# A fourth feature looked up through the matrix engine, gather slots and pairing rebuilt around it, per-tile output stores, and a compressed last tile

A Trainium2 kernel in raw Bass, reviewed for correctness before it was run.

## The reference

~~~python
import numpy as np
import jax
import jax.numpy as jnp
def _softmax(x, axis=-1):
    return jax.nn.softmax(x, axis=axis)
def _gelu(x):
    return jax.nn.gelu(x, approximate=True)
def _silu(x):
    return jax.nn.silu(x)
def _sigmoid(x):
    return jax.nn.sigmoid(x)
def _layernorm(x, axis=-1, eps=1e-05):
    m = jnp.mean(x, axis=axis, keepdims=True)
    v = jnp.var(x, axis=axis, keepdims=True)
    return (x - m) / jnp.sqrt(v + eps)
def _scatter_add(tgt, idx, src, axis=0):
    return tgt.at[idx].add(src)
def _segment_sum(src, seg, n):
    return jax.ops.segment_sum(src, seg, n)
kernel_name = 'mk_dlrm_tower_d1_rec_r8_ae9551'
def setup_inputs(seed: int=0):
    np.random.seed(seed)
    _w = jnp.asarray
    def _rec_inputs():
        import jax
        import jax.numpy as jnp
        _tk = jax.random.key(seed)
        dense_ctx = jax.random.normal(jax.random.fold_in(_tk, 190), (2048, 16), jnp.float32)
        ids = jnp.stack([jax.random.randint(jax.random.fold_in(_tk, 200 + f), (2048,), 0, v, jnp.int32) for f, v in enumerate([12500, 1000, 1250, 12500, 1250, 1250, 1000, 12500, 12500, 1250, 1250, 1250, 1250, 1250, 1250, 1250, 1250, 12500, 1000, 1250, 12500, 12500, 1250, 1000, 1000, 1000, 1250, 1250, 1000, 1250, 1250, 1000])], axis=1)
        tbl_0 = 0.05 * jax.random.normal(jax.random.fold_in(_tk, 500 + 0), (12500, 256), jnp.float32)
        tbl_1 = 0.05 * jax.random.normal(jax.random.fold_in(_tk, 500 + 1), (1000, 256), jnp.float32)
        tbl_2 = 0.05 * jax.random.normal(jax.random.fold_in(_tk, 500 + 2), (1250, 256), jnp.float32)
        tbl_3 = 0.05 * jax.random.normal(jax.random.fold_in(_tk, 500 + 3), (12500, 256), jnp.float32)
        tbl_4 = 0.05 * jax.random.normal(jax.random.fold_in(_tk, 500 + 4), (1250, 256), jnp.float32)
        tbl_5 = 0.05 * jax.random.normal(jax.random.fold_in(_tk, 500 + 5), (1250, 256), jnp.float32)
        tbl_6 = 0.05 * jax.random.normal(jax.random.fold_in(_tk, 500 + 6), (1000, 256), jnp.float32)
        tbl_7 = 0.05 * jax.random.normal(jax.random.fold_in(_tk, 500 + 7), (12500, 256), jnp.float32)
        tbl_8 = 0.05 * jax.random.normal(jax.random.fold_in(_tk, 500 + 8), (12500, 256), jnp.float32)
        tbl_9 = 0.05 * jax.random.normal(jax.random.fold_in(_tk, 500 + 9), (1250, 256), jnp.float32)
        tbl_10 = 0.05 * jax.random.normal(jax.random.fold_in(_tk, 500 + 10), (1250, 256), jnp.float32)
        tbl_11 = 0.05 * jax.random.normal(jax.random.fold_in(_tk, 500 + 11), (1250, 256), jnp.float32)
        tbl_12 = 0.05 * jax.random.normal(jax.random.fold_in(_tk, 500 + 12), (1250, 256), jnp.float32)
        tbl_13 = 0.05 * jax.random.normal(jax.random.fold_in(_tk, 500 + 13), (1250, 256), jnp.float32)
        tbl_14 = 0.05 * jax.random.normal(jax.random.fold_in(_tk, 500 + 14), (1250, 256), jnp.float32)
        tbl_15 = 0.05 * jax.random.normal(jax.random.fold_in(_tk, 500 + 15), (1250, 256), jnp.float32)
        tbl_16 = 0.05 * jax.random.normal(jax.random.fold_in(_tk, 500 + 16), (1250, 256), jnp.float32)
        tbl_17 = 0.05 * jax.random.normal(jax.random.fold_in(_tk, 500 + 17), (12500, 256), jnp.float32)
        tbl_18 = 0.05 * jax.random.normal(jax.random.fold_in(_tk, 500 + 18), (1000, 256), jnp.float32)
        tbl_19 = 0.05 * jax.random.normal(jax.random.fold_in(_tk, 500 + 19), (1250, 256), jnp.float32)
        tbl_20 = 0.05 * jax.random.normal(jax.random.fold_in(_tk, 500 + 20), (12500, 256), jnp.float32)
        tbl_21 = 0.05 * jax.random.normal(jax.random.fold_in(_tk, 500 + 21), (12500, 256), jnp.float32)
        tbl_22 = 0.05 * jax.random.normal(jax.random.fold_in(_tk, 500 + 22), (1250, 256), jnp.float32)
        tbl_23 = 0.05 * jax.random.normal(jax.random.fold_in(_tk, 500 + 23), (1000, 256), jnp.float32)
        tbl_24 = 0.05 * jax.random.normal(jax.random.fold_in(_tk, 500 + 24), (1000, 256), jnp.float32)
        tbl_25 = 0.05 * jax.random.normal(jax.random.fold_in(_tk, 500 + 25), (1000, 256), jnp.float32)
        tbl_26 = 0.05 * jax.random.normal(jax.random.fold_in(_tk, 500 + 26), (1250, 256), jnp.float32)
        tbl_27 = 0.05 * jax.random.normal(jax.random.fold_in(_tk, 500 + 27), (1250, 256), jnp.float32)
        tbl_28 = 0.05 * jax.random.normal(jax.random.fold_in(_tk, 500 + 28), (1000, 256), jnp.float32)
        tbl_29 = 0.05 * jax.random.normal(jax.random.fold_in(_tk, 500 + 29), (1250, 256), jnp.float32)
        tbl_30 = 0.05 * jax.random.normal(jax.random.fold_in(_tk, 500 + 30), (1250, 256), jnp.float32)
        tbl_31 = 0.05 * jax.random.normal(jax.random.fold_in(_tk, 500 + 31), (1000, 256), jnp.float32)
        _rk = jax.random.fold_in(_tk, 7)
        W_top1 = 0.0441942 * jax.random.normal(jax.random.fold_in(_tk, 801), (512, 512), jnp.float32)
        W_top2 = 0.0441942 * jax.random.normal(jax.random.fold_in(_tk, 802), (512, 256), jnp.float32)
        W_top3 = 0.0625 * jax.random.normal(jax.random.fold_in(_tk, 803), (256, 1), jnp.float32)
        b_top1 = jnp.zeros((512,), jnp.float32)
        b_top2 = jnp.zeros((256,), jnp.float32)
        return (dense_ctx, ids, tbl_0, tbl_1, tbl_2, tbl_3, tbl_4, tbl_5, tbl_6, tbl_7, tbl_8, tbl_9, tbl_10, tbl_11, tbl_12, tbl_13, tbl_14, tbl_15, tbl_16, tbl_17, tbl_18, tbl_19, tbl_20, tbl_21, tbl_22, tbl_23, tbl_24, tbl_25, tbl_26, tbl_27, tbl_28, tbl_29, tbl_30, tbl_31, W_top1, b_top1, W_top2, b_top2, W_top3)
    dense_ctx, ids, tbl_0, tbl_1, tbl_2, tbl_3, tbl_4, tbl_5, tbl_6, tbl_7, tbl_8, tbl_9, tbl_10, tbl_11, tbl_12, tbl_13, tbl_14, tbl_15, tbl_16, tbl_17, tbl_18, tbl_19, tbl_20, tbl_21, tbl_22, tbl_23, tbl_24, tbl_25, tbl_26, tbl_27, tbl_28, tbl_29, tbl_30, tbl_31, W_top1, b_top1, W_top2, b_top2, W_top3 = _rec_inputs()
    def _L0_rec_setup():
        import jax, jax.numpy as jnp
        import numpy as np
        B, N, D = (1024, 32, 256)
        key = jax.random.key(seed)
        x = jax.random.normal(key, (B, N, D), dtype=jnp.float32)
        return {'x': x}
    _L0_rec_all = _L0_rec_setup()
    _L0_rec_in = {k: v for k, v in _L0_rec_all.items() if k in ()}
    del _L0_rec_all
    return {'dense_ctx': dense_ctx, 'ids': ids, 'tbl_0': tbl_0, 'tbl_1': tbl_1, 'tbl_2': tbl_2, 'tbl_3': tbl_3, 'tbl_4': tbl_4, 'tbl_5': tbl_5, 'tbl_6': tbl_6, 'tbl_7': tbl_7, 'tbl_8': tbl_8, 'tbl_9': tbl_9, 'tbl_10': tbl_10, 'tbl_11': tbl_11, 'tbl_12': tbl_12, 'tbl_13': tbl_13, 'tbl_14': tbl_14, 'tbl_15': tbl_15, 'tbl_16': tbl_16, 'tbl_17': tbl_17, 'tbl_18': tbl_18, 'tbl_19': tbl_19, 'tbl_20': tbl_20, 'tbl_21': tbl_21, 'tbl_22': tbl_22, 'tbl_23': tbl_23, 'tbl_24': tbl_24, 'tbl_25': tbl_25, 'tbl_26': tbl_26, 'tbl_27': tbl_27, 'tbl_28': tbl_28, 'tbl_29': tbl_29, 'tbl_30': tbl_30, 'tbl_31': tbl_31, 'W_top1': W_top1, 'b_top1': b_top1, 'W_top2': W_top2, 'b_top2': b_top2, 'W_top3': W_top3}
def reference(dense_ctx, ids, tbl_0, tbl_1, tbl_2, tbl_3, tbl_4, tbl_5, tbl_6, tbl_7, tbl_8, tbl_9, tbl_10, tbl_11, tbl_12, tbl_13, tbl_14, tbl_15, tbl_16, tbl_17, tbl_18, tbl_19, tbl_20, tbl_21, tbl_22, tbl_23, tbl_24, tbl_25, tbl_26, tbl_27, tbl_28, tbl_29, tbl_30, tbl_31, W_top1, b_top1, W_top2, b_top2, W_top3):
    import jax
    import jax.numpy as jnp
    def _L0_rec_ref(x):
        import jax, jax.numpy as jnp
        import numpy as np
        B, N, D = (1024, 32, 256)
        b, n, d = x.shape
        iu, ju = jnp.triu_indices(n, k=1)
        dots = jnp.einsum('bnd,bmd->bnm', x, x)
        return dots[:, iu, ju]
    e = jnp.stack([tbl_0[ids[:, 0]], tbl_1[ids[:, 1]], tbl_2[ids[:, 2]], tbl_3[ids[:, 3]], tbl_4[ids[:, 4]], tbl_5[ids[:, 5]], tbl_6[ids[:, 6]], tbl_7[ids[:, 7]], tbl_8[ids[:, 8]], tbl_9[ids[:, 9]], tbl_10[ids[:, 10]], tbl_11[ids[:, 11]], tbl_12[ids[:, 12]], tbl_13[ids[:, 13]], tbl_14[ids[:, 14]], tbl_15[ids[:, 15]], tbl_16[ids[:, 16]], tbl_17[ids[:, 17]], tbl_18[ids[:, 18]], tbl_19[ids[:, 19]], tbl_20[ids[:, 20]], tbl_21[ids[:, 21]], tbl_22[ids[:, 22]], tbl_23[ids[:, 23]], tbl_24[ids[:, 24]], tbl_25[ids[:, 25]], tbl_26[ids[:, 26]], tbl_27[ids[:, 27]], tbl_28[ids[:, 28]], tbl_29[ids[:, 29]], tbl_30[ids[:, 30]], tbl_31[ids[:, 31]]], axis=1)
    z = _L0_rec_ref(e)
    z = z.reshape(z.shape[0], -1)
    h = jnp.concatenate([z, dense_ctx], axis=1)
    h = jnp.maximum(h @ W_top1 + b_top1, 0.0)
    h = jnp.maximum(h @ W_top2 + b_top2, 0.0)
    y = h @ W_top3
    return y
_drawn_inputs = setup_inputs
def setup_inputs(seed=0):
    import zlib
    import numpy as np
    out = dict(_drawn_inputs(seed))
    spreads = {'b_top1': (0.0, 0.1), 'b_top2': (0.0, 0.1)}
    factors = {}
    for name, (base, spread) in spreads.items():
        noise = np.random.default_rng([zlib.crc32(name.encode()), seed]).standard_normal(out[name].shape)
        drawn = base * np.exp(spread * noise) if base else spread * noise
        out[name] = jnp.asarray(drawn.astype(out[name].dtype))
    for name, factor in factors.items():
        out[name] = (out[name] * factor).astype(out[name].dtype)
    return out
~~~

## The kernel before

This version passed the check below.

~~~python
from contextlib import ExitStack
import concourse.bass as bass
from concourse import mybir
P = 128
F32 = mybir.dt.float32
F32R = mybir.dt.float32r
U32 = mybir.dt.uint32
ALU = mybir.AluOpType
ACT = mybir.ActivationFunctionType
N_FEAT = 32
DEPTH = 256
HALVES = DEPTH // P
N_DENSE = 16
QUADS = P // 4
GROUP = 4
GROUPS = QUADS // GROUP
PAIRS = N_FEAT // 2
SLOTS = 8
LOOKED = (1, 6, 18)
N_LOOK = len(LOOKED)
ROW_TILES = 8
K_TILES = 5
LATE = 24 * 16
CORNERS = LATE + 8 * 16
CORNER = 8 * 8
def pair_rows():
    def row(m, i):
        return i * (2 * N_FEAT - i - 1) // 2 + (m - i - 1) if i < m else -1
    rows = [row(m, i) for m in range(8, 32) for i in range(16)]
    rows += [row(m, i) for m in range(24, 32) for i in range(16, 32)]
    for corner in (0, 16):
        rows += [row(corner + m, corner + i) for m in range(8) for i in range(8)]
    n_pairs = N_FEAT * (N_FEAT - 1) // 2
    for c in range(N_DENSE):
        rows[CORNERS + CORNER * (c // 8) + c % 8] = n_pairs + c
    assert sorted(r for r in rows if r >= 0) == list(range(n_pairs + N_DENSE))
    return rows
def build(nc, ids, ids_looked, dense, tables, w1, b1, w2, b2, w3, y):
    batch = dense.shape[0]
    TILES = batch // P
    H1, H2 = w1.shape[2], w2.shape[1]
    M1, M2 = H1 // P, H2 // P
    ROWS = tables[LOOKED[0]].shape[0] // ROW_TILES
    assert all(tables[f].shape[0] == ROWS * ROW_TILES and ROWS <= P for f in LOOKED)
    with ExitStack() as ctx:
        def sb(name, shape, dt=F32):
            return ctx.enter_context(nc.sbuf_tensor(name, shape, dt))
        def ps(name, shape):
            return ctx.enter_context(nc.psum_tensor(name, shape, F32))
        def sem(name):
            return ctx.enter_context(nc.semaphore(name))
        ids_sb = [sb(f"ids_sb{k}", [P, N_FEAT], U32) for k in range(2)]
        X = sb("X", [P, N_FEAT, DEPTH])
        XT = [sb(f"XT{k}", [P, HALVES, P, N_FEAT]) for k in range(2)]
        table_hi = [sb(f"table_hi{n}", [P, ROW_TILES, DEPTH], F32R) for n in range(N_LOOK)]
        table_lo = [sb(f"table_lo{n}", [P, ROW_TILES, DEPTH], F32R) for n in range(N_LOOK)]
        stage = XT[1][:, :, :, :].rearrange("p h b f -> p (h b f)")[:, 0:N_LOOK * ROW_TILES * DEPTH].rearrange(
            "p (n r d) -> p n r d", n=N_LOOK, r=ROW_TILES)
        row_of = sb("row_of", [P, ROW_TILES])
        ids_all = [sb(f"ids_all{k}", [P, N_LOOK, P], mybir.dt.int32) for k in range(2)]
        onehot = [sb(f"onehot{k}", [P, ROW_TILES, P], F32R) for k in range(2)]
        Z = sb("Z", [P, N_FEAT, QUADS])
        T = sb("T", [P, N_FEAT, N_FEAT])
        C = sb("C", [P, K_TILES * P])
        TT = sb("TT", [P, K_TILES, P])
        h1 = sb("h1", [P, M1, P])
        h2 = sb("h2", [P, M2, P])
        y_sb = sb("y_sb", [1, batch])
        dense_sb = sb("dense_sb", [P, TILES, N_DENSE])
        w1_sb = sb("w1_sb", [P, K_TILES, H1])
        w2_sb = sb("w2_sb", [P, M1, H2])
        w3_sb = sb("w3_sb", [P, M2])
        b1_sb = sb("b1_sb", [P, M1])
        b2_sb = sb("b2_sb", [P, M2])
        ident = sb("ident", [P, P])
        xt_ps = [ps(f"xt_ps{k}", [P, 2, HALVES, P]) for k in range(2)]
        dots_ps = [ps(f"dots_ps{k}", [P, GROUP, P]) for k in range(2)]
        look_ps = [ps(f"look_ps{k}", [P, 2, DEPTH]) for k in range(2)]
        bank_a = ps("bank_a", [P, 4, P])
        bank_b = ps("bank_b", [P, 4, P])
        banks = [bank_a, bank_b]
        tables_landed = [sem(f"tables_landed{n}") for n in range(N_LOOK)]
        hi_ready = sem("hi_ready")
        lo_ready = sem("lo_ready")
        row_of_ready = sem("row_of_ready")
        ids_all_landed = [sem(f"ids_all_landed{k}") for k in range(2)]
        onehot_ready = sem("onehot_ready")
        looked_up = sem("looked_up")
        x_by_act = sem("x_by_act")
        ids_landed = [sem(f"ids_landed{k}") for k in range(2)]
        gathered = [sem(f"gathered{f}") for f in range(N_FEAT)]
        dense_landed = sem("dense_landed")
        w1_landed = sem("w1_landed")
        w2_landed = sem("w2_landed")
        small_landed = sem("small_landed")
        ident_zeroed = sem("ident_zeroed")
        ident_ready = sem("ident_ready")
        ids_waited = sem("ids_waited")
        slots_waited = sem("slots_waited")
        turned = sem("turned")
        xt_by_dve = sem("xt_by_dve")
        xt_by_act = sem("xt_by_act")
        dots_done = sem("dots_done")
        z_by_dve = sem("z_by_dve")
        z_by_act = sem("z_by_act")
        z_turned = sem("z_turned")
        c_by_act = sem("c_by_act")
        c_turned = sem("c_turned")
        banks_free = sem("banks_free")
        tt_by_dve = sem("tt_by_dve")
        tt_by_act = sem("tt_by_act")
        h1_summed = sem("h1_summed")
        h1_ready = sem("h1_ready")
        h2_summed = sem("h2_summed")
        h2_ready = sem("h2_ready")
        y_summed = sem("y_summed")
        y_stored = sem("y_stored")
        y_q = y_sb[:, :].rearrange("o (t q j) -> o t j q", q=QUADS, j=4)
        ids_rows = ids_looked.rearrange("(o n) (t b) -> t o n b", o=1, b=P).broadcast_to([TILES, P, N_LOOK, P])
        ids_tiles = ids.bitcast(U32).rearrange("(t p) f -> t p f", p=P)
        block = ctx.enter_context(nc.Block())
        @block.sync
        def _(sp):
            def load_ids(t, k):
                sp.dma_start(ids_sb[k][:, :], ids_tiles[t]).then_inc(ids_landed[k], 16)
                sp.dma_start(ids_all[k][:, :, :], ids_rows[t]).then_inc(ids_all_landed[k], 16)
            for t in range(2):
                load_ids(t, t)
            for n, f in enumerate(LOOKED):
                sp.dma_start(stage[0:ROWS, n], tables[f].rearrange("(r p) d -> p r d", p=ROWS)
                             ).then_inc(tables_landed[n], 16)
            dense_q = dense.rearrange("(t q j) c -> j q t c", j=4, q=QUADS)
            for j in range(4):
                sp.dma_start(dense_sb[32 * j:32 * j + 32, :, :], dense_q[j]).then_inc(dense_landed, 16)
            sp.dma_start(w1_sb[:, :, :], w1.rearrange("k p n -> p k n")).then_inc(w1_landed, 16)
            sp.dma_start(w2_sb[:, :, :], w2.rearrange("(k p) n -> p k n", p=P)).then_inc(w2_landed, 16)
            sp.dma_start(b1_sb[:, :], b1).then_inc(small_landed, 16)
            sp.dma_start(b2_sb[:, :], b2).then_inc(small_landed, 16)
            sp.dma_start(w3_sb[:, :], w3).then_inc(small_landed, 16)
            with sp.Fori(1, TILES // 2) as i:
                for k in range(2):
                    sp.wait_ge(turned, PAIRS * (2 * i + k - 1))
                    load_ids(2 * i + k, k)
            sp.wait_ge(banks_free, TILES + 1)
            sp.dma_start(y.rearrange("b o -> o b"), y_sb[:, :]).then_inc(y_stored, 16)
            sp.wait_ge(y_stored, 16)
        @block.gpsimd
        def _(pool):
            def gather_tile(t, k, first=False):
                pool.wait_ge(ids_landed[k], 8 * (t - k) + 16)
                pool.sem_inc(ids_waited, 1)
                for f in range(N_FEAT):
                    if not first and f % SLOTS == 0:
                        pool.wait_ge(turned, PAIRS * (t - 1) + (f + SLOTS) // 2)
                        pool.sem_inc(slots_waited, 1)
                    if f in LOOKED:
                        continue
                    pool.indirect_dma_start(
                        X[:, f, :], None, tables[f], bass.IndirectOffsetOnAxis(ids_sb[k][:, f:f + 1], 0)
                    ).then_inc(gathered[f], 16)
            pool.memset(ident[:, :], 0.0).then_inc(ident_zeroed, 1)
            pool.wait_ge(ident_zeroed, 1)
            pool.affine_select(out=ident[:, :], in_=ident[:, :], compare_op=ALU.not_equal, fill=1.0,
                               base=0, pattern=[[-1, P]], channel_multiplier=1).then_inc(ident_ready, 1)
            pool.iota(row_of[:, :], pattern=[[ROWS, ROW_TILES]], base=0, channel_multiplier=1,
                      allow_small_or_imprecise_dtypes=True).then_inc(row_of_ready, 1)
            gather_tile(0, 0, first=True)
            with pool.Fori(1, TILES // 2) as i:
                gather_tile(2 * i - 1, 1)
                gather_tile(2 * i, 0)
            gather_tile(TILES - 1, 1)
        @block.tensor
        def _(pe):
            def turn_pair(t, pair, first=False):
                if not (first and pair < 2):
                    pe.wait_ge((xt_by_dve, xt_by_act)[pair % 2], PAIRS // 2 * t + pair // 2)
                for e in range(2):
                    f = 2 * pair + e
                    if f in LOOKED:
                        pe.wait_ge(x_by_act, N_LOOK * t + LOOKED.index(f) + 1)
                    else:
                        pe.wait_ge(gathered[f], 16 * (t + 1))
                    for h in range(HALVES):
                        last = pe.transpose(xt_ps[pair % 2][:, e, h, :], X[:, f, h * P:(h + 1) * P], ident[:, :])
                last.then_inc(turned, 1)
            def look_up(t, k, n):
                at = N_LOOK * t + n
                b = (k + n) % 2
                pe.wait_ge(onehot_ready, at + 1)
                if not (k == 0 and n < 2 and type(t) is int and t == 0):
                    pe.wait_ge(x_by_act, at - 1)
                parts = [(part, r) for part in (table_hi[n], table_lo[n]) for r in range(ROW_TILES)]
                for part, r in parts:
                    last = pe.matmul(look_ps[b][:, 0, :], onehot[b][0:ROWS, r, :], part[0:ROWS, r, :],
                                     start=(part, r) == parts[0], stop=(part, r) == parts[-1])
                last.then_inc(looked_up, 1)
            def dots_group(u, k, g, first=False):
                if g == 0:
                    pe.wait_ge(xt_by_dve, PAIRS // 2 * (u + 1))
                    pe.wait_ge(xt_by_act, PAIRS // 2 * (u + 1))
                if not (first and g < 2):
                    pe.wait_ge(z_by_dve, GROUPS * u + g - 1)
                    pe.wait_ge(z_by_act, GROUPS * u + g - 1)
                for quad in range(GROUP):
                    for h in range(HALVES):
                        for c in range(2):
                            b = 4 * (GROUP * g + quad) + 2 * c
                            rows = XT[k][:, h, b:b + 2, :].rearrange("p j f -> p (j f)")
                            lanes = slice(64 * c, 64 * c + 64)
                            last = pe.matmul(dots_ps[g % 2][lanes, quad, lanes], rows, rows,
                                             start=(h == 0), stop=(h == HALVES - 1))
                last.then_inc(dots_done, 1)
            def turn_c(u):
                pe.wait_ge(c_by_act, u + 2)
                pe.wait_ge(banks_free, u + 1)
                for n in range(K_TILES):
                    out = bank_a[:, n, :] if n < 4 else bank_b[:, 0, :]
                    last = pe.transpose(out, C[:, n * P:(n + 1) * P], ident[:, :])
                last.then_inc(c_turned, 1)
            def layer1(u, chunks):
                for m in chunks:
                    if m == 0:
                        pe.wait_ge(tt_by_dve, u + 1)
                        pe.wait_ge(tt_by_act, u + 1)
                    if m >= 2:
                        pe.wait_ge(h1_ready, M1 * u + m - 1)
                    for k in range(K_TILES):
                        last = pe.matmul(banks[m % 2][:, m, :], w1_sb[:, k, m * P:(m + 1) * P], TT[:, k, :],
                                         start=(k == 0), stop=(k == K_TILES - 1))
                    last.then_inc(h1_summed, 1)
            def layer2(u):
                pe.wait_ge(h1_ready, M1 * (u + 1))
                for m in range(M2):
                    for k in range(M1):
                        last = pe.matmul(banks[m % 2][:, m, :], w2_sb[:, k, m * P:(m + 1) * P], h1[:, k, :],
                                         start=(k == 0), stop=(k == M1 - 1))
                    last.then_inc(h2_summed, 1)
            def layer3(u):
                pe.wait_ge(h2_ready, M2 * (u + 1))
                for k in range(M2):
                    last = pe.matmul(bank_a[0:1, 3, :], w3_sb[:, k:k + 1], h2[:, k, :],
                                     start=(k == 0), stop=(k == M2 - 1))
                last.then_inc(y_summed, 1)
            def layers_after(pair, u):
                if pair == 4:
                    turn_c(u)
                if pair in (6, 7, 8, 9):
                    layer1(u, [pair - 6])
                if pair == 12:
                    layer2(u)
                if pair == 14:
                    layer3(u)
            def tile_step(t, k, dots=True, layered=True, look=True):
                for pair in range(PAIRS):
                    turn_pair(t, pair, not dots)
                    if dots and pair % 2 == 1:
                        dots_group(t - 1, 1 - k, pair // 2, not layered)
                    if layered:
                        layers_after(pair, t - 2)
                    if look and pair in (3, 7, 11):
                        look_up(t + 1, 1 - k, pair // 4)
            pe.sem_inc(c_turned, 1)
            pe.wait_ge(ident_ready, 1)
            pe.wait_ge(lo_ready, N_LOOK)
            pe.wait_ge(hi_ready, N_LOOK)
            for n in range(N_LOOK):
                look_up(0, 0, n)
            tile_step(0, 0, dots=False, layered=False)
            tile_step(1, 1, layered=False)
            pe.wait_ge(w1_landed, 16)
            pe.wait_ge(w2_landed, 16)
            pe.wait_ge(small_landed, 48)
            with pe.Fori(1, TILES // 2 - 1) as i:
                tile_step(2 * i, 0)
                tile_step(2 * i + 1, 1)
            tile_step(TILES - 2, 0)
            tile_step(TILES - 1, 1, look=False)
            for pair in range(PAIRS):
                if pair % 2 == 1:
                    dots_group(TILES - 1, 1, pair // 2)
                layers_after(pair, TILES - 2)
            turn_c(TILES - 1)
            layer1(TILES - 1, range(M1))
            layer2(TILES - 1)
            layer3(TILES - 1)
        def copy_dots(engine_copy, g, j):
            lanes = slice(32 * j, 32 * j + 32)
            src = dots_ps[g % 2][lanes, :, 32 * j:32 * j + 32]
            dst = Z[lanes, :, g * GROUP:(g + 1) * GROUP].rearrange("p m q -> p q m")
            return engine_copy(dst, src)
        def copy_turned(engine_copy, k, pair):
            dst = XT[k][:, :, :, 2 * pair:2 * pair + 2].rearrange("p h b e -> p e h b")
            return engine_copy(dst, xt_ps[pair % 2][:, :, :, :])
        @block.vector
        def _(dve):
            def copy(dst, src):
                return dve.tensor_copy(dst, src)
            def even_pair(t, k, pair, early=False):
                dve.wait_ge(turned, PAIRS * t + pair + 1)
                if pair == 0 and not early:
                    dve.wait_ge(dots_done, GROUPS * (t - 1))
                copy_turned(copy, k, pair).then_inc(xt_by_dve, 1)
            def dots_group(u, g, first=False):
                dve.wait_ge(dots_done, GROUPS * u + g + 1)
                if g == 0 and not first:
                    dve.wait_ge(z_turned, u)
                copy_dots(copy, g, 0)
                copy_dots(copy, g, 1).then_inc(z_by_dve, 1)
            def turn_z(u):
                dve.wait_ge(z_by_dve, GROUPS * (u + 1))
                dve.wait_ge(z_by_act, GROUPS * (u + 1))
                dve.wait_ge(c_by_act, u + 1)
                dve.transpose(T[:, :, :], Z[:, :, :]).then_inc(z_turned, 1)
            def operand(u):
                dve.wait_ge(c_turned, u + 2)
                dve.tensor_copy(TT[:, 0:4, :], bank_a[:, :, :]).then_inc(tt_by_dve, 1)
            def make_onehot(t, k, n):
                at = N_LOOK * t + n
                if n == 0:
                    dve.wait_ge(ids_all_landed[k], 8 * (t - k) + 16)
                if not (k == 0 and n < 2 and type(t) is int and t == 0):
                    dve.wait_ge(looked_up, at - 1)
                dve.tensor_tensor(onehot[(k + n) % 2][:, :, :],
                                  ids_all[k][:, n:n + 1, :].broadcast_to([P, ROW_TILES, P]),
                                  row_of[:, :].rearrange("p (r o) -> p r o", o=1).broadcast_to([P, ROW_TILES, P]),
                                  ALU.is_equal).then_inc(onehot_ready, 1)
            def tile_step(t, k, dots=True, layered=True, look=True):
                for pair in range(0, PAIRS, 2):
                    even_pair(t, k, pair, not layered)
                    if look and pair in (0, 4, 8):
                        make_onehot(t + 1, 1 - k, pair // 4)
                    if layered and pair == 0:
                        turn_z(t - 2)
                    if layered and pair == 4:
                        operand(t - 2)
                    if dots:
                        dots_group(t - 1, pair // 2, not layered)
            for n in range(N_LOOK):
                dve.wait_ge(hi_ready, n + 1)
                dve.tensor_tensor(table_lo[n][0:ROWS], stage[0:ROWS, n], table_hi[n][0:ROWS].bitcast(F32),
                                  ALU.subtract).then_inc(lo_ready, 1)
            dve.wait_ge(row_of_ready, 1)
            for n in range(N_LOOK):
                make_onehot(0, 0, n)
            tile_step(0, 0, dots=False, layered=False)
            dve.wait_ge(lo_ready, N_LOOK)
            tile_step(1, 1, layered=False)
            with dve.Fori(1, TILES // 2 - 1) as i:
                tile_step(2 * i, 0)
                tile_step(2 * i + 1, 1)
            tile_step(TILES - 2, 0)
            tile_step(TILES - 1, 1, look=False)
            turn_z(TILES - 2)
            for g in range(GROUPS):
                dots_group(TILES - 1, g)
                if g == 2:
                    operand(TILES - 2)
            turn_z(TILES - 1)
            operand(TILES - 1)
        @block.scalar
        def _(act):
            def copy(dst, src):
                return act.activation(dst, src, ACT.Copy)
            def odd_pair(t, k, pair, early=False):
                act.wait_ge(turned, PAIRS * t + pair + 1)
                if pair == 1 and not early:
                    act.wait_ge(dots_done, GROUPS * (t - 1))
                copy_turned(copy, k, pair).then_inc(xt_by_act, 1)
            def dots_group(u, g, first=False):
                act.wait_ge(dots_done, GROUPS * u + g + 1)
                if g == 0 and not first:
                    act.wait_ge(z_turned, u)
                copy_dots(copy, g, 2)
                copy_dots(copy, g, 3).then_inc(z_by_act, 1)
            def pick(u):
                corners = C[:, CORNERS:].rearrange("p (a m i) -> p a m i", a=2, i=8)
                act.wait_ge(c_turned, u + 1)
                copy(corners[:, :, 0, :], dense_sb[:, u, :].rearrange("p (a c) -> p a c", a=2))
                act.wait_ge(z_turned, u + 1)
                copy(C[:, 0:LATE].rearrange("p (m i) -> p m i", i=16), T[:, 8:32, 0:16])
                copy(C[:, LATE:CORNERS].rearrange("p (m i) -> p m i", i=16), T[:, 24:32, 16:32])
                copy(corners[:, 0, 1:8, :], T[:, 1:8, 0:8])
                copy(corners[:, 1, 1:8, :], T[:, 17:24, 16:24]).then_inc(c_by_act, 1)
            def operand(u):
                act.wait_ge(c_turned, u + 2)
                copy(TT[:, 4, :], bank_b[:, 0, :]).then_inc(tt_by_act, 1)
            def relu1(u, chunks):
                for m in chunks:
                    act.wait_ge(h1_summed, M1 * u + m + 1)
                    act.activation(h1[:, m, :], banks[m % 2][:, m, :], ACT.Relu, bias=b1_sb[:, m:m + 1]).then_inc(h1_ready, 1)
            def relu2(u):
                for m in range(M2):
                    act.wait_ge(h2_summed, M2 * u + m + 1)
                    act.activation(h2[:, m, :], banks[m % 2][:, m, :], ACT.Relu, bias=b2_sb[:, m:m + 1]).then_inc(h2_ready, 1)
            def out(u):
                act.wait_ge(y_summed, u + 1)
                copy(y_q[:, u, :, :], bank_a[0:1, 3, :].rearrange("o (j q) -> o j q", j=4)).then_inc(banks_free, 1)
            def layers_after(pair, u):
                if pair == 1:
                    pick(u)
                if pair == 5:
                    operand(u)
                if pair == 7:
                    relu1(u, [0])
                if pair == 9:
                    relu1(u, [1, 2])
                if pair == 11:
                    relu1(u, [3])
                if pair == 13:
                    relu2(u)
                if pair == 15:
                    out(u)
            def store_looked(t, k, n):
                act.wait_ge(looked_up, N_LOOK * t + n + 1)
                copy(X[:, LOOKED[n], :], look_ps[(k + n) % 2][:, 0, :]).then_inc(x_by_act, 1)
            def tile_step(t, k, dots=True, layered=True, look=True):
                for pair in range(1, PAIRS, 2):
                    odd_pair(t, k, pair, not layered)
                    if layered:
                        layers_after(pair, t - 2)
                    if look and pair in (5, 9, 13):
                        store_looked(t + 1, 1 - k, pair // 4 - 1)
                    if dots:
                        dots_group(t - 1, pair // 2, not layered)
            act.sem_inc(banks_free, 1)
            act.sem_inc(c_by_act, 1)
            for n in range(N_LOOK):
                act.wait_ge(tables_landed[n], 16)
                copy(table_hi[n][0:ROWS], stage[0:ROWS, n]).then_inc(hi_ready, 1)
            for n in range(N_LOOK):
                store_looked(0, 0, n)
            tile_step(0, 0, dots=False, layered=False)
            act.wait_ge(lo_ready, N_LOOK)
            tile_step(1, 1, layered=False)
            act.wait_ge(dense_landed, 64)
            act.wait_ge(small_landed, 48)
            with act.Fori(1, TILES // 2 - 1) as i:
                tile_step(2 * i, 0)
                tile_step(2 * i + 1, 1)
            tile_step(TILES - 2, 0)
            tile_step(TILES - 1, 1, look=False)
            for pair in range(1, PAIRS, 2):
                layers_after(pair, TILES - 2)
                dots_group(TILES - 1, pair // 2)
            pick(TILES - 1)
            operand(TILES - 1)
            relu1(TILES - 1, range(M1))
            relu2(TILES - 1)
            out(TILES - 1)
def kernel(**inputs):
    import numpy as np
    import concourse.bacc as bacc
    from concourse.bass_utils import run_bass_kernel_spmd
    nc = bacc.Bacc("TRN2", target_bir_lowering=False, num_devices=1)
    arrays = {}
    def given(name, a):
        a = np.ascontiguousarray(a)
        arrays[name] = a
        return nc.dram_tensor(name, a.shape, mybir.dt.from_np(a.dtype), kind="ExternalInput").ap()
    w_top1 = np.asarray(inputs["W_top1"])
    w1 = np.zeros((K_TILES * P, w_top1.shape[1]), w_top1.dtype)
    rows = np.array(pair_rows())
    w1[rows >= 0] = w_top1[rows[rows >= 0]]
    ids = given("ids", inputs["ids"])
    ids_looked = given("ids_looked", np.asarray(inputs["ids"])[:, list(LOOKED)].T)
    dense = given("dense_ctx", inputs["dense_ctx"])
    tables = [given(f"tbl_{f}", inputs[f"tbl_{f}"]) for f in range(N_FEAT)]
    w1 = given("w1", w1.reshape(K_TILES, P, -1))
    b1 = given("b1", np.asarray(inputs["b_top1"]).reshape(-1, P).T)
    w2 = given("w2", inputs["W_top2"])
    b2 = given("b2", np.asarray(inputs["b_top2"]).reshape(-1, P).T)
    w3 = given("w3", np.asarray(inputs["W_top3"]).reshape(-1, P).T)
    y = nc.dram_tensor("y", (dense.shape[0], 1), F32, kind="ExternalOutput").ap()
    build(nc, ids, ids_looked, dense, tables, w1, b1, w2, b2, w3, y)
    result = run_bass_kernel_spmd(nc, [arrays], core_ids=[0])
    return result.results[0]["y"]
~~~

## The change

The change moves one more 1000-row table (feature 23) from indirect gathers to the one-hot matmul lookup. To pay for it, X shrinks to 14 slots filled twice per tile, and a two-row buffer XL holds the looked-up rows. Features are regrouped so that each fourth pair holds one looked-up feature, and lookups run two ahead of their use. Results are stored per tile from a 128-wide buffer. The final tile runs its layer and dot work at double rate to shorten the tail.

~~~diff
--- before.py
+++ after.py
@@ -14,16 +14,35 @@
 QUADS = P // 4
 GROUP = 4
 GROUPS = QUADS // GROUP
 PAIRS = N_FEAT // 2
-SLOTS = 8
-LOOKED = (1, 6, 18)
+LOOKED = (1, 6, 18, 23)
 N_LOOK = len(LOOKED)
+LOOK_PAIR = tuple(PAIRS * (n + 1) // N_LOOK - 1 for n in range(N_LOOK))
+GATHERED = tuple(f for f in range(N_FEAT) if f not in LOOKED)
+N_GATHER = len(GATHERED)
+SLOTS = N_GATHER // 2 if N_GATHER % 2 == 0 else N_GATHER // 3
+ROUNDS = N_GATHER // SLOTS
+assert SLOTS * ROUNDS == N_GATHER
 ROW_TILES = 8
 K_TILES = 5
 LATE = 24 * 16
 CORNERS = LATE + 8 * 16
 CORNER = 8 * 8
+def feature_pairs():
+    pairs, ends, gathered = [], [], 0
+    for pair in range(PAIRS):
+        both = []
+        for e in range(2):
+            if e == 1 and pair in LOOK_PAIR:
+                n = LOOK_PAIR.index(pair)
+                both.append((LOOKED[n], ("looked", n)))
+            else:
+                both.append((GATHERED[gathered], ("gathered", gathered)))
+                gathered += 1
+        pairs.append(sorted(both))
+        ends.append(gathered)
+    return pairs, ends
 def pair_rows():
     def row(m, i):
         return i * (2 * N_FEAT - i - 1) // 2 + (m - i - 1) if i < m else -1
     rows = [row(m, i) for m in range(8, 32) for i in range(16)]
@@ -34,14 +53,33 @@
     for c in range(N_DENSE):
         rows[CORNERS + CORNER * (c // 8) + c % 8] = n_pairs + c
     assert sorted(r for r in rows if r >= 0) == list(range(n_pairs + N_DENSE))
     return rows
+def look_ahead(look, pairs, t, k, first, last):
+    for n in range(N_LOOK):
+        if LOOK_PAIR[n] in pairs:
+            if n + 2 < N_LOOK:
+                look(t, k, n + 2, first)
+            elif not last:
+                look(t + 1, 1 - k, n + 2 - N_LOOK, False)
+def steps_after(pair, t, last, dots_after, layers_after):
+    if not last:
+        layers_after(pair, t - 2)
+        dots_after(pair, t - 1)
+    elif pair < PAIRS // 2:
+        for p in (2 * pair, 2 * pair + 1):
+            layers_after(p, t - 2)
+            dots_after(p, t - 1)
+    else:
+        for p in (2 * pair - PAIRS, 2 * pair - PAIRS + 1):
+            layers_after(p, t - 1)
 def build(nc, ids, ids_looked, dense, tables, w1, b1, w2, b2, w3, y):
     batch = dense.shape[0]
     TILES = batch // P
     H1, H2 = w1.shape[2], w2.shape[1]
     M1, M2 = H1 // P, H2 // P
     ROWS = tables[LOOKED[0]].shape[0] // ROW_TILES
+    feature_pair, ends = feature_pairs()
     assert all(tables[f].shape[0] == ROWS * ROW_TILES and ROWS <= P for f in LOOKED)
     with ExitStack() as ctx:
         def sb(name, shape, dt=F32):
             return ctx.enter_context(nc.sbuf_tensor(name, shape, dt))
@@ -49,14 +87,17 @@
             return ctx.enter_context(nc.psum_tensor(name, shape, F32))
         def sem(name):
             return ctx.enter_context(nc.semaphore(name))
         ids_sb = [sb(f"ids_sb{k}", [P, N_FEAT], U32) for k in range(2)]
-        X = sb("X", [P, N_FEAT, DEPTH])
+        X = sb("X", [P, SLOTS, DEPTH])
+        XL = sb("XL", [P, 2, DEPTH])
         XT = [sb(f"XT{k}", [P, HALVES, P, N_FEAT]) for k in range(2)]
         table_hi = [sb(f"table_hi{n}", [P, ROW_TILES, DEPTH], F32R) for n in range(N_LOOK)]
         table_lo = [sb(f"table_lo{n}", [P, ROW_TILES, DEPTH], F32R) for n in range(N_LOOK)]
-        stage = XT[1][:, :, :, :].rearrange("p h b f -> p (h b f)")[:, 0:N_LOOK * ROW_TILES * DEPTH].rearrange(
-            "p (n r d) -> p n r d", n=N_LOOK, r=ROW_TILES)
+        stage = []
+        for xt in reversed(XT):
+            wide = xt[:, :, :, :].rearrange("p h b f -> p (h b f)").rearrange("p (n r d) -> p n r d", r=ROW_TILES, d=DEPTH)
+            stage += [wide[:, n] for n in range(wide.shape[1])]
         row_of = sb("row_of", [P, ROW_TILES])
         ids_all = [sb(f"ids_all{k}", [P, N_LOOK, P], mybir.dt.int32) for k in range(2)]
         onehot = [sb(f"onehot{k}", [P, ROW_TILES, P], F32R) for k in range(2)]
         Z = sb("Z", [P, N_FEAT, QUADS])
@@ -64,9 +105,9 @@
         C = sb("C", [P, K_TILES * P])
         TT = sb("TT", [P, K_TILES, P])
         h1 = sb("h1", [P, M1, P])
         h2 = sb("h2", [P, M2, P])
-        y_sb = sb("y_sb", [1, batch])
+        y_sb = sb("y_sb", [1, P])
         dense_sb = sb("dense_sb", [P, TILES, N_DENSE])
         w1_sb = sb("w1_sb", [P, K_TILES, H1])
         w2_sb = sb("w2_sb", [P, M1, H2])
         w3_sb = sb("w3_sb", [P, M2])
@@ -87,9 +128,9 @@
         onehot_ready = sem("onehot_ready")
         looked_up = sem("looked_up")
         x_by_act = sem("x_by_act")
         ids_landed = [sem(f"ids_landed{k}") for k in range(2)]
-        gathered = [sem(f"gathered{f}") for f in range(N_FEAT)]
+        gathered = [sem(f"gathered{n}") for n in range(SLOTS)]
         dense_landed = sem("dense_landed")
         w1_landed = sem("w1_landed")
         w2_landed = sem("w2_landed")
         small_landed = sem("small_landed")
@@ -114,21 +155,23 @@
         h2_summed = sem("h2_summed")
         h2_ready = sem("h2_ready")
         y_summed = sem("y_summed")
         y_stored = sem("y_stored")
-        y_q = y_sb[:, :].rearrange("o (t q j) -> o t j q", q=QUADS, j=4)
+        y_q = y_sb[:, :].rearrange("o (q j) -> o j q", q=QUADS, j=4)
+        y_tiles = y.rearrange("(t b) o -> t o b", b=P)
         ids_rows = ids_looked.rearrange("(o n) (t b) -> t o n b", o=1, b=P).broadcast_to([TILES, P, N_LOOK, P])
         ids_tiles = ids.bitcast(U32).rearrange("(t p) f -> t p f", p=P)
         block = ctx.enter_context(nc.Block())
         @block.sync
         def _(sp):
             def load_ids(t, k):
                 sp.dma_start(ids_sb[k][:, :], ids_tiles[t]).then_inc(ids_landed[k], 16)
                 sp.dma_start(ids_all[k][:, :, :], ids_rows[t]).then_inc(ids_all_landed[k], 16)
+            sp.sem_inc(y_stored, 16)
             for t in range(2):
                 load_ids(t, t)
             for n, f in enumerate(LOOKED):
-                sp.dma_start(stage[0:ROWS, n], tables[f].rearrange("(r p) d -> p r d", p=ROWS)
+                sp.dma_start(stage[n][0:ROWS], tables[f].rearrange("(r p) d -> p r d", p=ROWS)
                              ).then_inc(tables_landed[n], 16)
             dense_q = dense.rearrange("(t q j) c -> j q t c", j=4, q=QUADS)
             for j in range(4):
                 sp.dma_start(dense_sb[32 * j:32 * j + 32, :, :], dense_q[j]).then_inc(dense_landed, 16)
@@ -136,29 +179,37 @@
             sp.dma_start(w2_sb[:, :, :], w2.rearrange("(k p) n -> p k n", p=P)).then_inc(w2_landed, 16)
             sp.dma_start(b1_sb[:, :], b1).then_inc(small_landed, 16)
             sp.dma_start(b2_sb[:, :], b2).then_inc(small_landed, 16)
             sp.dma_start(w3_sb[:, :], w3).then_inc(small_landed, 16)
-            with sp.Fori(1, TILES // 2) as i:
+            def next_ids(t, k):
+                sp.wait_ge(turned, PAIRS * (t - 1))
+                load_ids(t, k)
+            def store_y(u):
+                sp.wait_ge(banks_free, u + 2)
+                sp.dma_start(y_tiles[u], y_sb[:, :]).then_inc(y_stored, 16)
+            for t in (2, 3):
+                next_ids(t, t % 2)
+            with sp.Fori(2, TILES // 2) as i:
                 for k in range(2):
-                    sp.wait_ge(turned, PAIRS * (2 * i + k - 1))
-                    load_ids(2 * i + k, k)
-            sp.wait_ge(banks_free, TILES + 1)
-            sp.dma_start(y.rearrange("b o -> o b"), y_sb[:, :]).then_inc(y_stored, 16)
-            sp.wait_ge(y_stored, 16)
+                    next_ids(2 * i + k, k)
+                    store_y(2 * i + k - 4)
+            for u in range(TILES - 4, TILES):
+                store_y(u)
+            sp.wait_ge(y_stored, 16 * (TILES + 1))
         @block.gpsimd
         def _(pool):
             def gather_tile(t, k, first=False):
                 pool.wait_ge(ids_landed[k], 8 * (t - k) + 16)
                 pool.sem_inc(ids_waited, 1)
-                for f in range(N_FEAT):
-                    if not first and f % SLOTS == 0:
-                        pool.wait_ge(turned, PAIRS * (t - 1) + (f + SLOTS) // 2)
+                for g, f in enumerate(GATHERED):
+                    if g % 2 == 0 and not (first and g < SLOTS):
+                        before = min(g + 1, N_GATHER - 1) - SLOTS
+                        pair = next(p for p in range(PAIRS) if ends[p] > before % N_GATHER)
+                        pool.wait_ge(turned, PAIRS * (t if before >= 0 else t - 1) + pair + 1)
                         pool.sem_inc(slots_waited, 1)
-                    if f in LOOKED:
-                        continue
                     pool.indirect_dma_start(
-                        X[:, f, :], None, tables[f], bass.IndirectOffsetOnAxis(ids_sb[k][:, f:f + 1], 0)
-                    ).then_inc(gathered[f], 16)
+                        X[:, g % SLOTS, :], None, tables[f], bass.IndirectOffsetOnAxis(ids_sb[k][:, f:f + 1], 0)
+                    ).then_inc(gathered[g % SLOTS], 16)
             pool.memset(ident[:, :], 0.0).then_inc(ident_zeroed, 1)
             pool.wait_ge(ident_zeroed, 1)
             pool.affine_select(out=ident[:, :], in_=ident[:, :], compare_op=ALU.not_equal, fill=1.0,
                                base=0, pattern=[[-1, P]], channel_multiplier=1).then_inc(ident_ready, 1)
@@ -170,25 +221,26 @@
                 gather_tile(2 * i, 0)
             gather_tile(TILES - 1, 1)
         @block.tensor
         def _(pe):
-            def turn_pair(t, pair, first=False):
+            def turn_pair(t, k, pair, first=False):
                 if not (first and pair < 2):
                     pe.wait_ge((xt_by_dve, xt_by_act)[pair % 2], PAIRS // 2 * t + pair // 2)
-                for e in range(2):
-                    f = 2 * pair + e
-                    if f in LOOKED:
-                        pe.wait_ge(x_by_act, N_LOOK * t + LOOKED.index(f) + 1)
+                for e, (f, (source, n)) in enumerate(feature_pair[pair]):
+                    if source == "looked":
+                        pe.wait_ge(x_by_act, N_LOOK * t + n + 1)
+                        rows = XL[:, (N_LOOK * k + n) % 2, :]
                     else:
-                        pe.wait_ge(gathered[f], 16 * (t + 1))
+                        pe.wait_ge(gathered[n % SLOTS], 16 * (ROUNDS * t + n // SLOTS + 1))
+                        rows = X[:, n % SLOTS, :]
                     for h in range(HALVES):
-                        last = pe.transpose(xt_ps[pair % 2][:, e, h, :], X[:, f, h * P:(h + 1) * P], ident[:, :])
+                        last = pe.transpose(xt_ps[pair % 2][:, e, h, :], rows[:, h * P:(h + 1) * P], ident[:, :])
                 last.then_inc(turned, 1)
-            def look_up(t, k, n):
+            def look_up(t, k, n, first=False):
                 at = N_LOOK * t + n
-                b = (k + n) % 2
+                b = (N_LOOK * k + n) % 2
                 pe.wait_ge(onehot_ready, at + 1)
-                if not (k == 0 and n < 2 and type(t) is int and t == 0):
+                if not (first and n < 2):
                     pe.wait_ge(x_by_act, at - 1)
                 parts = [(part, r) for part in (table_hi[n], table_lo[n]) for r in range(ROW_TILES)]
                 for part, r in parts:
                     last = pe.matmul(look_ps[b][:, 0, :], onehot[b][0:ROWS, r, :], part[0:ROWS, r, :],
@@ -249,23 +301,25 @@
                 if pair == 12:
                     layer2(u)
                 if pair == 14:
                     layer3(u)
-            def tile_step(t, k, dots=True, layered=True, look=True):
+            def tile_step(t, k, dots=True, layered=True, last=False):
+                def dots_after(pair, u):
+                    if dots and pair % 2 == 1:
+                        dots_group(u, 1 - k, pair // 2, not layered)
+                def layers(pair, u):
+                    if layered:
+                        layers_after(pair, u)
                 for pair in range(PAIRS):
-                    turn_pair(t, pair, not dots)
-                    if dots and pair % 2 == 1:
-                        dots_group(t - 1, 1 - k, pair // 2, not layered)
-                    if layered:
-                        layers_after(pair, t - 2)
-                    if look and pair in (3, 7, 11):
-                        look_up(t + 1, 1 - k, pair // 4)
+                    turn_pair(t, k, pair, not dots)
+                    steps_after(pair, t, last, dots_after, layers)
+                    look_ahead(look_up, (pair,), t, k, not dots, last)
             pe.sem_inc(c_turned, 1)
             pe.wait_ge(ident_ready, 1)
             pe.wait_ge(lo_ready, N_LOOK)
             pe.wait_ge(hi_ready, N_LOOK)
-            for n in range(N_LOOK):
-                look_up(0, 0, n)
+            for n in range(2):
+                look_up(0, 0, n, first=True)
             tile_step(0, 0, dots=False, layered=False)
             tile_step(1, 1, layered=False)
             pe.wait_ge(w1_landed, 16)
             pe.wait_ge(w2_landed, 16)
@@ -273,13 +327,11 @@
             with pe.Fori(1, TILES // 2 - 1) as i:
                 tile_step(2 * i, 0)
                 tile_step(2 * i + 1, 1)
             tile_step(TILES - 2, 0)
-            tile_step(TILES - 1, 1, look=False)
-            for pair in range(PAIRS):
-                if pair % 2 == 1:
-                    dots_group(TILES - 1, 1, pair // 2)
-                layers_after(pair, TILES - 2)
+            tile_step(TILES - 1, 1, last=True)
+            for g in range(GROUPS):
+                dots_group(TILES - 1, 1, g)
             turn_c(TILES - 1)
             layer1(TILES - 1, range(M1))
             layer2(TILES - 1)
             layer3(TILES - 1)
@@ -288,9 +340,10 @@
             src = dots_ps[g % 2][lanes, :, 32 * j:32 * j + 32]
             dst = Z[lanes, :, g * GROUP:(g + 1) * GROUP].rearrange("p m q -> p q m")
             return engine_copy(dst, src)
         def copy_turned(engine_copy, k, pair):
-            dst = XT[k][:, :, :, 2 * pair:2 * pair + 2].rearrange("p h b e -> p e h b")
+            (f0, _), (f1, _) = feature_pair[pair]
+            dst = XT[k][:, :, :, f0:f1 + 1:f1 - f0].rearrange("p h b e -> p e h b")
             return engine_copy(dst, xt_ps[pair % 2][:, :, :, :])
         @block.vector
         def _(dve):
             def copy(dst, src):
@@ -313,49 +366,49 @@
                 dve.transpose(T[:, :, :], Z[:, :, :]).then_inc(z_turned, 1)
             def operand(u):
                 dve.wait_ge(c_turned, u + 2)
                 dve.tensor_copy(TT[:, 0:4, :], bank_a[:, :, :]).then_inc(tt_by_dve, 1)
-            def make_onehot(t, k, n):
+            def make_onehot(t, k, n, first=False):
                 at = N_LOOK * t + n
                 if n == 0:
                     dve.wait_ge(ids_all_landed[k], 8 * (t - k) + 16)
-                if not (k == 0 and n < 2 and type(t) is int and t == 0):
+                if not (first and n < 2):
                     dve.wait_ge(looked_up, at - 1)
-                dve.tensor_tensor(onehot[(k + n) % 2][:, :, :],
+                dve.tensor_tensor(onehot[(N_LOOK * k + n) % 2][:, :, :],
                                   ids_all[k][:, n:n + 1, :].broadcast_to([P, ROW_TILES, P]),
                                   row_of[:, :].rearrange("p (r o) -> p r o", o=1).broadcast_to([P, ROW_TILES, P]),
                                   ALU.is_equal).then_inc(onehot_ready, 1)
-            def tile_step(t, k, dots=True, layered=True, look=True):
+            def tile_step(t, k, dots=True, layered=True, last=False):
+                def dots_after(pair, u):
+                    if dots and pair % 2 == 0:
+                        dots_group(u, pair // 2, not layered)
+                def layers_after(pair, u):
+                    if layered and pair == 0:
+                        turn_z(u)
+                    if layered and pair == 4:
+                        operand(u)
                 for pair in range(0, PAIRS, 2):
                     even_pair(t, k, pair, not layered)
-                    if look and pair in (0, 4, 8):
-                        make_onehot(t + 1, 1 - k, pair // 4)
-                    if layered and pair == 0:
-                        turn_z(t - 2)
-                    if layered and pair == 4:
-                        operand(t - 2)
-                    if dots:
-                        dots_group(t - 1, pair // 2, not layered)
+                    look_ahead(make_onehot, (pair, pair + 1), t, k, not dots, last)
+                    for p in (pair, pair + 1):
+                        steps_after(p, t, last, dots_after, layers_after)
             for n in range(N_LOOK):
                 dve.wait_ge(hi_ready, n + 1)
-                dve.tensor_tensor(table_lo[n][0:ROWS], stage[0:ROWS, n], table_hi[n][0:ROWS].bitcast(F32),
+                dve.tensor_tensor(table_lo[n][0:ROWS], stage[n][0:ROWS], table_hi[n][0:ROWS].bitcast(F32),
                                   ALU.subtract).then_inc(lo_ready, 1)
+            dve.wait_ge(lo_ready, N_LOOK)
             dve.wait_ge(row_of_ready, 1)
-            for n in range(N_LOOK):
-                make_onehot(0, 0, n)
+            for n in range(2):
+                make_onehot(0, 0, n, first=True)
             tile_step(0, 0, dots=False, layered=False)
-            dve.wait_ge(lo_ready, N_LOOK)
             tile_step(1, 1, layered=False)
             with dve.Fori(1, TILES // 2 - 1) as i:
                 tile_step(2 * i, 0)
                 tile_step(2 * i + 1, 1)
             tile_step(TILES - 2, 0)
-            tile_step(TILES - 1, 1, look=False)
-            turn_z(TILES - 2)
+            tile_step(TILES - 1, 1, last=True)
             for g in range(GROUPS):
                 dots_group(TILES - 1, g)
-                if g == 2:
-                    operand(TILES - 2)
             turn_z(TILES - 1)
             operand(TILES - 1)
         @block.scalar
         def _(act):
@@ -393,56 +446,58 @@
                     act.wait_ge(h2_summed, M2 * u + m + 1)
                     act.activation(h2[:, m, :], banks[m % 2][:, m, :], ACT.Relu, bias=b2_sb[:, m:m + 1]).then_inc(h2_ready, 1)
             def out(u):
                 act.wait_ge(y_summed, u + 1)
-                copy(y_q[:, u, :, :], bank_a[0:1, 3, :].rearrange("o (j q) -> o j q", j=4)).then_inc(banks_free, 1)
+                act.wait_ge(y_stored, 16 * (u + 1))
+                copy(y_q, bank_a[0:1, 3, :].rearrange("o (j q) -> o j q", j=4)).then_inc(banks_free, 1)
             def layers_after(pair, u):
                 if pair == 1:
                     pick(u)
                 if pair == 5:
                     operand(u)
                 if pair == 7:
-                    relu1(u, [0])
+                    relu1(u, [0, 1])
                 if pair == 9:
-                    relu1(u, [1, 2])
-                if pair == 11:
-                    relu1(u, [3])
+                    relu1(u, [2, 3])
                 if pair == 13:
                     relu2(u)
                 if pair == 15:
                     out(u)
-            def store_looked(t, k, n):
+            def store_looked(t, k, n, first=False):
                 act.wait_ge(looked_up, N_LOOK * t + n + 1)
-                copy(X[:, LOOKED[n], :], look_ps[(k + n) % 2][:, 0, :]).then_inc(x_by_act, 1)
-            def tile_step(t, k, dots=True, layered=True, look=True):
+                b = (N_LOOK * k + n) % 2
+                copy(XL[:, b, :], look_ps[b][:, 0, :]).then_inc(x_by_act, 1)
+            def tile_step(t, k, dots=True, layered=True, last=False):
+                def dots_after(pair, u):
+                    if dots and pair % 2 == 1:
+                        dots_group(u, pair // 2, not layered)
+                def layers(pair, u):
+                    if layered:
+                        layers_after(pair, u)
                 for pair in range(1, PAIRS, 2):
                     odd_pair(t, k, pair, not layered)
-                    if layered:
-                        layers_after(pair, t - 2)
-                    if look and pair in (5, 9, 13):
-                        store_looked(t + 1, 1 - k, pair // 4 - 1)
-                    if dots:
-                        dots_group(t - 1, pair // 2, not layered)
+                    for p in (pair - 1, pair):
+                        steps_after(p, t, last, dots_after, layers)
+                    look_ahead(store_looked, (pair - 1, pair), t, k, not dots, last)
             act.sem_inc(banks_free, 1)
             act.sem_inc(c_by_act, 1)
             for n in range(N_LOOK):
                 act.wait_ge(tables_landed[n], 16)
-                copy(table_hi[n][0:ROWS], stage[0:ROWS, n]).then_inc(hi_ready, 1)
-            for n in range(N_LOOK):
+                copy(table_hi[n][0:ROWS], stage[n][0:ROWS]).then_inc(hi_ready, 1)
+            act.wait_ge(lo_ready, N_LOOK)
+            for n in range(2):
                 store_looked(0, 0, n)
             tile_step(0, 0, dots=False, layered=False)
-            act.wait_ge(lo_ready, N_LOOK)
             tile_step(1, 1, layered=False)
             act.wait_ge(dense_landed, 64)
             act.wait_ge(small_landed, 48)
             with act.Fori(1, TILES // 2 - 1) as i:
                 tile_step(2 * i, 0)
                 tile_step(2 * i + 1, 1)
             tile_step(TILES - 2, 0)
-            tile_step(TILES - 1, 1, look=False)
-            for pair in range(1, PAIRS, 2):
-                layers_after(pair, TILES - 2)
-                dots_group(TILES - 1, pair // 2)
+            tile_step(TILES - 1, 1, last=True)
+            for g in range(GROUPS):
+                dots_group(TILES - 1, g)
             pick(TILES - 1)
             operand(TILES - 1)
             relu1(TILES - 1, range(M1))
             relu2(TILES - 1)
~~~

## The check

The check is the build for the chip, then a run in the instruction-level simulator with its race detector on. The run must end, and the outputs must be finite and agree with the reference within bounds. The ways it can end:

A. it passes
B. a data race: two accesses to the same memory (SBUF, PSUM or DRAM) that nothing orders, a PSUM bank conflict among them
C. a semaphore race: a wait that different increments can meet, or an increment or clear that is not ordered with a wait and can change what the wait sees
D. deadlock or hang: instructions wait on each other for ever, whether the build finds the cycle, the simulator stops, or the run times out
E. NaN or inf turns up in an output or on the way
F. wrong values: finite, but they differ from the reference by more than the check allows
G. a read of memory that was never written or still holds another tile's data, or an access out of bounds
H. the build refuses the kernel: no space, an operand or instruction that the hardware rules do not allow, or a check of the builder such as low-precision accumulation
I. the chip stops the program with an error

## The review, before the run

**Pairing and layout.** `GATHERED` has 28 entries, so `SLOTS`=14 and `ROUNDS`=2. `LOOK_PAIR` is (3, 7, 11, 15), and `ends` is 2,4,6,7,9,11,13,14,16,18,20,21,23,25,27,28. All 32 features appear once. The mixed pairs sort to (1,8), (6,15), (18,24) and (23,31). The slice `f0:f1+1:f1-f0` selects exactly two columns each time, for example 1:9:7 and 23:32:8. `turn_pair` and `copy_turned` walk the same sorted list, so the XT columns are right.

**X slots (Pool writes, PE reads).** Each even g waits for the previous users of its own slot and the next one.
- g=0 gives before=-13, which is 15 mod 28, so pair 8 of tile t-1.
- g=6 gives 21, so pair 12. g=12 gives 27, so pair 15.
- g=14 gives 1, so pair 0 of the same tile. g=20 gives 7, so pair 4. g=26 gives 13, so pair 7.

Each slot has one gather in flight. PE's wait `16 * (ROUNDS * t + n // SLOTS + 1)` therefore has a single meaning. No cycle exists: g=14 is needed at pair 8 and waits only for pair 0.

**XL, look_ps, onehot.** All use parity of 4t+n.
- ACT stores item at+2 only after `odd_pair` has waited for the turn that read item at. At pair 3, for example, the wait is turned ≥ 16t+4.
- `look_up` waits x_by_act ≥ at-1, and `make_onehot` waits looked_up ≥ at-1.
- Only items 0 and 1 skip these waits through `first`.

**ids buffers.** A reload for tile t waits turned ≥ 16(t-1). By then every gather and lookup of tile t-2 has been consumed.

**y_sb and y_stored.** This area deserves the least trust.
- `sp.sem_inc(y_stored, 16)` seeds a semaphore that DMAs later increment. The Trainium skill's page "DMA: Bandwidth & Descriptors" advises that a DMA semaphore be 0 at first DMA use.
- The ordering itself holds. `out(u)` waits 16(u+1), and store u waits banks_free ≥ u+2, which comes from `out(u)`. One store is in flight at a time, and no wait can be met by the wrong increment.
- The loop stores u=0..11 and the tail stores 12..15. The end wait is 16·17=272.
- SP blocking is safe. `store_y(u-1)` follows `next_ids(u+3)`, which needs turned ≥ 16(u+2). That is already met when ACT reaches `out(u)` in tile u+2.

**Regular tile.** ACT now does chunks 0 and 1 at pair 7 and chunks 2 and 3 at pair 9. PE issues chunk 1 at pair 7, before the dots. Chunk 2 waits for ReLU 0 and chunk 3 for ReLU 1, so bank_a and bank_b are never written while read. Moving `store_looked` after the dots costs nothing, since item 4t+2 is needed only at pair 11.

**Last tile.**
- PE pairs 0–7 run dots groups 0–7 of tile 14 and all layers of tile 13.
- `turn_c(13)` at pair 2 needs `pick(13)` (ACT pair 1), which needs `turn_z(13)` (DVE pair 0).
- Chunks 0,1 fall at PE pair 3 against ACT pair 3, and chunks 2,3 at PE pair 4 against ACT pair 5.
- Layer 2 is at pair 6 and layer 3 at pair 7, with `relu2` then `out(13)` at ACT pair 7.
- PE turns before its layers, so ACT's turned waits are met.
- Pairs 8–15 repeat this for tile 14: `turn_z` at DVE 8, `pick` at ACT 9, `turn_c` at PE 10.
- `dots_group(15, 0)` waits z_turned ≥ 15, which DVE pair 8 supplies.

**Staging.** XT[1] holds 4·2048 floats, exactly four tables. Both writers of XT[1] wait for lo_ready first.

**Space.** SBUF is about 192,800 bytes per partition, down from about 199,500. PSUM stays at eight banks, and there are fewer semaphores.

**Strided XT writes.** DVE and ACT write disjoint elements, as before. They interleave more finely now, but they were already interleaved within each 32-wide row.

**Numerics.** The hi/lo split is unchanged. Table 23 has 1000 rows, matching 8·125.

Chances: A 86%, B 3%, C 3%, D 3%, E 0.5%, F 2%, G 0.5%, H 1.5%, I 0.5%.

Forecast: A

## The result

The version passed the check.

## An earlier try

An earlier version of this change deadlocked:

~~~text
DeadlockException: Deadlock detected!
simulate(): machine quiescent with 9 timeline(s) still parked — deadlock:
  core 0 I-1322: parked on SemWait { wait: SyncWait { sync_type: semaphore, id: 109, ant_name: Some("onehot_ready"), wait_mode: sem_ge_reg, wait_value: None, wait_reg: Some("PE_tmp_1319") }, receive_overhead_ns: 12 }
  core 0 I-3156: parked on SemWait { wait: SyncWait { sync_type: semaphore, id: 142, ant_name: Some("z_turned"), wait_mode: sem_ge_reg, wait_value: None, wait_reg: Some("DVE_tmp_3146") }, receive_overhead_ns: 7 }
  core 0 I-3157: parked on DeviceAcquire { device: Engine { engine: DVE, component: WAIT_STAGE }, role: OTHER, parts: DeviceParts { mask: 65535, mode: 0 } }
  core 0 I-3160: parked on DeviceAcquire { device: Engine { engine: DVE, component: WAIT_STAGE }, role: OTHER, parts: DeviceParts { mask: 65535, mode: 0 } }
  core 0 I-3618: parked on SemWait { wait: SyncWait { sync_type: semaphore, id: 142, ant_name: Some("z_turned"), wait_mode: sem_ge_reg, wait_value: None, wait_reg: Some("Activation_tmp_3608") }, receive_overhead_ns: 8 }
[cut]
~~~

From that version to this one:

~~~diff
--- before.py
+++ after.py
@@ -63,12 +63,12 @@
                 look(t + 1, 1 - k, n + 2 - N_LOOK, False)
 def steps_after(pair, t, last, dots_after, layers_after):
     if not last:
+        layers_after(pair, t - 2)
         dots_after(pair, t - 1)
-        layers_after(pair, t - 2)
     elif pair < PAIRS // 2:
         for p in (2 * pair, 2 * pair + 1):
+            layers_after(p, t - 2)
             dots_after(p, t - 1)
-            layers_after(p, t - 2)
     else:
         for p in (2 * pair - PAIRS, 2 * pair - PAIRS + 1):
             layers_after(p, t - 1)
~~~

## Which parts matter

Each of these was run through the same check:

- the change without its part at lines 174 to 292 (from `def turn_pair(t, pair, first=False):`) of the kernel before: was refused by the build ("IndexError: list index out of range /   line 223, in build: @block.tensor /   line 319, in _: tile_step(0, 0, dots=False, layered=False)")

## Why

**The order inside a step, decided by the earlier try.** The only edit between the deadlocked version and this one is the order in `steps_after`: `layers_after(pair, t - 2)` now precedes `dots_after(pair, t - 1)`.

On DVE, `dots_group(t - 1, 0)` runs `dve.wait_ge(z_turned, u)`, because it overwrites Z. The value t-1 is reached only when `turn_z(t - 2)` has finished, and that instruction is also on DVE. In the earlier order the waiter came first in DVE's code and the increment later, so DVE waited for itself.

The first layered tile is t=2, trip i=1 of the loop. There the wait is `z_turned` ≥ 1 while the count is 0.

The parked list fits:
- DVE is on `z_turned`.
- ACT is on `z_turned`. In that order its pair 1 reaches `dots_group(1, 0)` before `pick(0)`, and both need DVE's `turn_z(0)`.
- PE is on `onehot_ready`. Its pair 3 runs `look_up(2, 0, 2)`, whose one-hot DVE builds only at pair 2, behind the stuck wait.

Now `turn_z` precedes group 0 at DVE pair 0. The last tile keeps the order, with `turn_z(13)` before group 0 of tile 14. The kernel before also ran `turn_z` first.

**Gather slots.** Pool waits only at even g, so each wait must cover two slots, hence `min(g + 1, N_GATHER - 1) - SLOTS`. At g=6 this gives 21 mod 28, read in pair 12. Covering only g=6 itself gives 20, read in pair 11. The gather g=7 could then overwrite slot 7 while PE still had to read it (not run).

The same wait leaves one gather in flight per slot. `16 * (ROUNDS * t + n // SLOTS + 1)` on PE can therefore be met by one gather only.

**XL.** Two rows serve four lookups per tile. ACT stores item at+2 after `odd_pair` has waited for the turn that read item at. For n=2 at pair 3 that is `turned` ≥ 16t+4. The wait on `looked_up` in `store_looked` gives the same order a second time, because PE issues the lookup of item at+2 after that turn.

**Banks.** ACT takes chunks 0 and 1 at pair 7. PE issues them at its pairs 6 and 7, neither behind a wait for a ReLU of this tile, and chunk 1 is in `bank_b`. Chunks 2 and 3 wait through `if m >= 2:` for the ReLU of the chunk two before, which used the same bank.

**Output.** `y_sb` is one tile wide. `out(u)` waits `16 * (u + 1)`, which the seed plus u stores reach. Store u waits `banks_free` ≥ u+2, and only `out(u)` completes that count. The end wait is 16·17 = 272; with 256 the last store could still be in flight (not run).

**Staging.** XT[1] holds 8192 floats per partition, exactly four tables. DVE and ACT both wait `lo_ready` before any tile.

**What the evidence does not settle.** The run without the PE part ended in an IndexError at build. That fits the old `gathered[f]` against 14 semaphores, where f=14 at pair 7 is the first index too large; the frame shown stops at `tile_step`. It shows that the parts belong together and says nothing of ordering. No run isolates the slots, XL, the banks or the stores; those rest on the counts above and on the passing run.

## On a chip

The store path seeds `y_stored` with `sp.sem_inc(y_stored, 16)` before any DMA uses it, while the Trainium skill's page "DMA: Bandwidth & Descriptors" says that a DMA semaphore must be 0 at its first DMA use. The simulator accepted the seed; no chip run is shown, so whether it is harmless there is open.

## The review in hindsight

The forecast was right, and the counts that carried it hold: the slot waits pair by pair, XL's store after the turn wait, and 16(u+1) against the y stores.

There is one real gap. The "Regular tile" paragraph covers ACT's ReLU chunks and the moved `store_looked`. It never sets DVE's `turn_z(t - 2)` against `dots_group(t - 1, 0)`, which waits on it from the same queue. The review checked that relation only at the end: "`dots_group(15, 0)` waits z_turned ≥ 15, which DVE pair 8 supplies". For tiles 2 to 14 and for the first half of the last tile, the order of the two calls in `steps_after` is what prevents a deadlock, and the earlier try had it the other way round. The forecast was correct on that point, but the review shows no check of it.

## What to carry to other kernels

When separate per-engine schedules are folded into one shared helper, list for each engine the waits whose increment comes from that same engine, and check that the increment stands earlier in its code. Here a swap of two calls made DVE wait for its own later `turn_z`, and PE and ACT then parked behind it on semaphores that DVE feeds. Start with the first trip where the wait is not skipped, since here tile 0 runs no dots group and tile 1 passes `first`, which hides it.
